# A change to a kernel

A Trainium2 kernel in Tile for eight cores. Each change is traced through the code before it is run; then its result is given, and at the end why.

## The inputs

From the reference program:

~~~python
kernel_name = 'mk_adj_ffn_d1_adj_r2_de0d4d'
~~~

The reference program's inputs, by name, type and shape, before any split over the cores:

~~~text
x: bfloat16 [4096, 128]
adj: bfloat16 [4096, 4096]
L0_gnn_neigh_W: bfloat16 [128, 128]
L0_gnn_lin_W: bfloat16 [128, 256]
L0_ffn_ln1_w: bfloat16 [128]
L0_ffn_ln2_w: bfloat16 [128]
L0_ffn_wq: bfloat16 [128, 128]
L0_ffn_wk: bfloat16 [64, 128]
L0_ffn_wv: bfloat16 [64, 128]
L0_ffn_wo: bfloat16 [128, 128]
L0_ffn_router_w: bfloat16 [8, 128]
L0_ffn_w1: bfloat16 [8, 341, 128]
L0_ffn_w2: bfloat16 [8, 128, 341]
L0_ffn_w3: bfloat16 [8, 341, 128]
~~~

## The kernel

This version passes the check below. Parts that the changes do not touch are left out, as marked.

~~~python
import numpy as np
from contextlib import ExitStack
import concourse.bass as bass
import concourse.tile as tile
from concourse import mybir
from concourse.masks import make_identity
BF = mybir.dt.bfloat16
F32 = mybir.dt.float32
FR = mybir.dt.float32r
I32 = mybir.dt.int32
ACTF = mybir.ActivationFunctionType
OP = mybir.AluOpType
AX = mybir.AxisListType
N = 4096
C = 128
NT = 512
HD = 32
NE = 8
HID = 341
GROUPS = [list(range(8))]
SUB = [(0, 114), (114, 114), (228, 113)]
def input_shard_spec():
    return {}
def _tables():
# ... lines 25 to 29 left out
    for r in range(8):
        cs[r, :, 0, :] = np.tile(cos[r::8].T, (4, 1))
        cs[r, :, 1, :] = np.tile(sin[r::8].T, (4, 1))
# ... lines 33 to 39 left out
def kernel(tc, ins, outs):
# ... lines 41 to 47 left out
    def rsqrt(pool, v, n, tag):
        it = pool.tile([128, n], I32, tag=tag + "i", name=tag + "i")
        y = pool.tile([128, n], F32, tag=tag + "y", name=tag + "y")
        h = pool.tile([128, n], F32, tag=tag + "h", name=tag + "h")
        t = pool.tile([128, n], F32, tag=tag + "t", name=tag + "t")
# ... lines 53 to 56 left out
        for _ in range(2):
# ... lines 58 to 62 left out
            eng.scalar_tensor_tensor(y[:], t[:], 1.5, y[:], op0=OP.add, op1=OP.mult)
        return y
    with ExitStack() as es:
        cp = es.enter_context(tc.sbuf_pool(name="const", bufs=1))
        wk_ = es.enter_context(tc.sbuf_pool(name="work", bufs=2))
        ident = cp.tile([128, 128], BF, name="ident")
        ident32 = cp.tile([128, 128], F32, name="ident32")
        maskf = cp.tile([128, 17], F32, name="maskf")
        ln1 = cp.tile([128, 1], BF, name="ln1")
        ln2 = cp.tile([128, 1], BF, name="ln2")
        ln1f = cp.tile([128, 1], F32, name="ln1f")
        ln2f = cp.tile([128, 1], F32, name="ln2f")
        W1T = cp.tile([128, NE * HID + 1], BF, name="W1T")
        W3T = cp.tile([128, NE * HID + 1], BF, name="W3T")
        W2T = cp.tile([114, 24, C], BF, name="W2T")
        WoA = cp.tile([64, 4, 130], F32, name="WoA")
        RwT = cp.tile([128, 8], F32, name="RwT")
        Qst = cp.tile([97, 4, NT + 48], FR, name="Qst")
        snd = [cp.tile([128, 384], FR, name=f"snd{i}") for i in range(2)]
        x1 = cp.tile([128, 4, C], F32, name="x1")
        xnr = cp.tile([128, 4, C], F32, name="xnr")
        KG = [cp.tile([128, 8, 384], FR, name="KG0"), None]
        gp = tc.sbuf_pool(name="gnnB", bufs=1)
        gpe = gp.__enter__()
        ga = tc.sbuf_pool(name="gnnA", bufs=1, side="right")
        gae = ga.__enter__()
        nw = gpe.tile([128, C], BF, name="nw")
        lw = gpe.tile([128, 2 * C], BF, name="lw")
        wq = gpe.tile([128, C], BF, name="wq")
        wkv = gpe.tile([128, C], BF, name="wkv")
        wo = gpe.tile([128, C], BF, name="wo")
        rw = gpe.tile([8, C], BF, name="rw")
        xo = gpe.tile([128, 4, C], BF, name="xo")
        WqT = gpe.tile([128, 2, C], FR, name="WqT")
        WkT = gpe.tile([128, 2, C], FR, name="WkT")
        WvT = gpe.tile([128, C], FR, name="WvT")
        L1T = gpe.tile([128, C], F32, name="L1T")
        L2T = gpe.tile([128, C], F32, name="L2T")
        nwc = gpe.tile([128, C], F32, name="nwc")
        MM = gpe.tile([128, 129], F32, name="MM")
        cs = gpe.tile([128, 2, NT], F32, name="cs")
        w1n = gpe.tile([128, 22, C], BF, name="w1n")
        w3n = gpe.tile([128, 22, C], BF, name="w3n")
        w2n = gpe.tile([128, NE, HID + 1], BF, name="w2n")
        xzf = gpe.tile([128, 4, C], F32, name="xzf")
        fo = gpe.tile([128, 4, C], F32, name="fo")
        foS = gpe.tile([128, 4, C], FR, name="foS")
        foT = gpe.tile([128, 4, C], F32, name="foT")
        fA = gae.tile([128, 32, C], FR, name="fA")
        adj_t = [gae.tile([128, N], BF, name=f"adj{b}") for b in range(4)]
# ... lines 113 to 117 left out
        def load_adj(b):
            for hf in range(2):
                nc.sync.dma_start(
                    out=adj_t[b][:, 2048 * hf:2048 * hf + 2048],
                    in_=adjv[bass.ds(pid, 1), b, :, 2048 * hf:2048 * hf + 2048].rearrange("o p j -> (o p) j"))
# ... lines 123 to 128 left out
        nc.scalar.dma_start(out=ln2[:], in_=ins["L0_ffn_ln2_w"].rearrange("(p o) -> p o", o=1))
        make_identity(nc, ident[:])
        nc.gpsimd.memset(foS[:, :, 127:128].bitcast(F32), 1.0)
        gate = gpe.tile([1, 4], F32, name="gate")
        nwl = gpe.tile([128, 1], F32, name="nwl")
        nc.gpsimd.tensor_copy(nwl[:], nw[:, 127:128])
        nc.gpsimd.tensor_scalar(nwc[:], nw[:], nwl[:, 0:1], 0.0, op0=OP.subtract, op1=OP.add)
        nc.gpsimd.tensor_copy(MM[:, 128:129], ident[:, 127:128])
        nc.gpsimd.memset(Qst[:, :, NT:].bitcast(F32), 0.0)
        chk = cp.tile([128, 20], F32, name="chk")
        ones1 = cp.tile([128, 1], F32, name="ones1")
        flag = cp.tile([1, 1], I32, name="flag")
        nc.gpsimd.memset(ones1[:], 1.0)
        nc.gpsimd.tensor_copy(ident32[:], ident[:])
        nc.gpsimd.memset(WoA[:], 0.0)
        nc.gpsimd.memset(WoA[32:33, :, 128:129], 1.0)
        nc.gpsimd.memset(w2n[:, :, HID:HID + 1], 0.0)
        nc.gpsimd.memset(W1T[:, NE * HID:], 0.0)
        nc.gpsimd.memset(W3T[:, NE * HID:], 0.0)
        st = gpe.tile([128, 4, 6], F32, name="st")
        for b in range(4):
            nc.vector.bn_stats(st[:, b, :], xo[:, b, :])
        me, mo, ve, vo = st[:, :, 1], st[:, :, 4], st[:, :, 2], st[:, :, 5]
        dm = gpe.tile([128, 4], F32, name="dm")
        mean = gpe.tile([128, 4], F32, name="mean")
        var = gpe.tile([128, 4], F32, name="var")
        nc.vector.tensor_tensor(dm[:], me, mo, op=OP.subtract)
        nc.vector.tensor_tensor(var[:], ve, vo, op=OP.add)
        nc.vector.tensor_tensor(mean[:], me, mo, op=OP.add)
# ... lines 158 to 182 left out
        for b in range(4):
            nc.vector.tensor_scalar(fo[:, b, :], xo[:, b, :], mean[:, b:b + 1], rs[:, b:b + 1],
                                    op0=OP.subtract, op1=OP.mult)
        nc.gpsimd.tensor_copy(ln1f[:], ln1[:])
        nc.gpsimd.tensor_copy(ln2f[:], ln2[:])
        pp = tc.psum_pool(name="psA", bufs=2)
        ppe = pp.__enter__()
        def bank():
            return ppe.tile([128, 512], F32, tag="mi", name="mi", bufs=3)
        def trbank():
            return ppe.tile([128, 1024], BF, tag="tr", name="tr", bufs=3)
        ats = {}
        nev = [0]
        def T(P, g, i):
            if i == 0:
                ats[P, g] = gae.tile([128, 8, 2, 128], FR, tag="at", name="at", bufs=5)
            at = ats[P, g]
            pt = trbank()
            av = adj_t[2 * P + i][:].rearrange("t (b p r) -> t r b p", b=4, r=8)
            for m in range(8):
                k = 8 * g + m
                nc.tensor.transpose(pt[:, 128 * m:128 * m + 128], av[:, k // 4, k % 4, :], ident[:])
            src = pt[:].rearrange("p (a b) -> p a b", a=8)
            if P == 0 and nev[0] % 2 == 1:
                nc.vector.tensor_copy(at[:, :, i, :], src)
            else:
                nc.scalar.copy(at[:, :, i, :], src)
            nev[0] += 1
        pAs = {}
        def M(P, g):
            if g == 0:
                pAs[P] = ppe.tile([128, 512], F32, tag="A", name="pA", bufs=2)
            at = ats.pop((P, g))
            for m in range(8):
                k = 8 * g + m
                nc.tensor.matmul(pAs[P][:, 0:256], lhsT=fA[:, k, :], rhs=at[:, m].rearrange("p i t -> p (i t)"),
                                 start=(k == 0), stop=(k == 31))
        def smalls1():
            p = trbank()
            nc.tensor.transpose(p[:, 0:128], lw[:, 0:128], ident[:])
            nc.tensor.transpose(p[:, 128:256], lw[:, 128:256], ident[:])
            nc.scalar.copy(L1T[:], p[:, 0:128])
            nc.scalar.copy(L2T[:], p[:, 128:256])
            pm = bank()
            nc.tensor.matmul(pm[:, 0:128], lhsT=nwc[:], rhs=L2T[:], start=True, stop=True)
            nc.scalar.copy(MM[:, 0:128], pm[:, 0:128])
        def smalls2():
# ... lines 230 to 243 left out
            for o in range(2):
                nc.scalar.copy(WvT[:, 64 * o:64 * o + 64], p[:, 192:256])
        def smalls3():
            p = trbank()
            nc.tensor.transpose(p[:, 0:128], wo[:], ident[:])
            nc.tensor.transpose(p[0:128, 128:136], rw[:], ident[0:8, 0:8])
            for h in range(4):
                nc.scalar.copy(WoA[0:32, h, 0:128], p[32 * h:32 * h + 32, 0:128])
            nc.scalar.copy(RwT[:], p[:, 128:136])
        def ownf1():
            p = bank()
            for b in range(4):
                nc.tensor.transpose(p[:, 128 * b:128 * b + 128], fo[:, b, :], ident32[:])
            nc.scalar.copy(foT[:].rearrange("p b c -> p (b c)"), p[:])
        def ownf2():
            pz = bank()
            for b in range(4):
                nc.tensor.matmul(pz[:, 128 * b:128 * b + 128], lhsT=foT[:, b, :], rhs=L1T[:], start=True, stop=True)
            nc.vector.tensor_tensor(xzf[:].rearrange("p b c -> p (b c)"), xo[:].rearrange("p b c -> p (b c)"), pz[:], op=OP.add)
        ATs = {}
        def evac_A(P):
            ATs[P] = wk_.tile([128, 2, 128], F32, tag="AT", name="AT")
            nc.vector.tensor_copy(ATs[P][:].rearrange("p i t -> p (i t)"), pAs.pop(P)[:, 0:256])
        def chain(P, qfirst):
            bs = (2 * P, 2 * P + 1)
            AT = ATs[P]
# ... lines 270 to 273 left out
            rd = wk_.tile([128, 2], F32, tag="rd", name="rd")
            nc.vector.tensor_scalar(rd[:], pzv[:, :, 128], 1.0, None, op0=OP.add)
            nc.vector.reciprocal(rd[:], rd[:])
            s6 = wk_.tile([128, 2, 6], F32, tag="s6", name="s6")
            mv = wk_.tile([128, 2, 2], F32, tag="mv", name="mv")
            va = wk_.tile([128, 2, 2], F32, tag="va", name="va")
# ... lines 280 to 288 left out
            hb = wk_.tile([128, 2, C], F32, tag="hb", name="hb")
# ... lines 290 to 297 left out
            hT = wk_.tile([128, 2, 256], FR, tag="hT", name="hT")
# ... lines 299 to 301 left out
            def proj(dst, w):
                for l in range(2):
                    nc.tensor.matmul(dst, lhsT=w, rhs=hT[:, l, :], start=(l == 0), stop=(l == 1))
            yield
            tb = slice(256 * P, 256 * P + 256)
            def kpart():
# ... lines 308 to 315 left out
                t1 = wk_.tile([128, 256], F32, tag="t1", name="t1", bufs=1)
                t2 = wk_.tile([128, 256], F32, tag="t2", name="t2", bufs=1)
# ... lines 318 to 323 left out
                for g in range(2):
                    ls = slice(64 * g + 32, 64 * g + 64)
                    nc.vector.tensor_tensor(sd[ls], t1[ls], sd[ls].bitcast(F32), op=OP.subtract)
            def qpart():
                pq = bank()
# ... lines 329 to 331 left out
                q1 = wk_.tile([128, 256], F32, tag="q1", name="q1", bufs=1)
                q2 = wk_.tile([128, 256], F32, tag="q2", name="q2", bufs=1)
                qh = wk_.tile([128, 256], FR, tag="qh", name="qh", bufs=1)
                nc.vector.tensor_tensor(q1[:], pqv[:, 0, :], cs[:, 0, tb], op=OP.mult)
                nc.vector.tensor_tensor(q2[:], pqv[:, 1, :], cs[:, 1, tb], op=OP.mult)
                nc.vector.tensor_tensor(q1[:], q1[:], q2[:], op=OP.add)
                nc.vector.tensor_copy(qh[:], q1[:])
                for h in range(4):
                    hs = slice(32 * h, 32 * h + 32)
                    nc.vector.tensor_tensor(Qst[64:96, h, tb], q1[hs, :], qh[hs, :].bitcast(F32), op=OP.subtract)
                    nc.scalar.copy(Qst[0:32, h, tb], qh[hs, :].bitcast(F32))
                    nc.gpsimd.tensor_copy(Qst[32:64, h, tb], qh[hs, :].bitcast(F32))
            for f in ((qpart, kpart) if qfirst else (kpart, qpart)):
                f()
                yield
        wprep = []
        for (t, TT) in ((w1n, W1T), (w3n, W3T)):
            for g in range(3):
                def f(t=t, TT=TT, g=g):
                    nk = min(8, 22 - 8 * g)
                    pw = trbank()
                    for m in range(nk):
                        nc.tensor.transpose(pw[:, 124 * m:124 * m + 124], t[0:124, 8 * g + m, :], ident[0:124, 0:124])
                    dst = TT[:, 0:NE * HID].rearrange("c (p k) -> c k p", k=22)[:, 8 * g:8 * g + nk, :]
                    nc.scalar.copy(dst, pw[:, 0:124 * nk].rearrange("c (k p) -> c k p", p=124))
                wprep.append(f)
        for g in range(3):
            def f(g=g):
                pw = trbank()
                for m in range(8):
                    u = 8 * g + m
                    e, j = divmod(u, 3)
                    o, n = SUB[j]
                    nc.tensor.transpose(pw[0:114, 128 * m:128 * m + 128], w2n[:, e, o:o + 114], ident[:])
                nc.scalar.copy(W2T[:, 8 * g:8 * g + 8, :].rearrange("p a b -> p (a b)"), pw[0:114, :])
            wprep.append(f)
        def gather(i):
            with tc.collective(replica_groups=GROUPS, shared_outs=[KG[i][:]], sems=1) as cc:
                (recv,) = cc.sems
                inc = cc.remote_dma_broadcast_einops(KG[i][:], snd[i][:], remote_sem=recv,
                                                     repeat="R p f -> S p R f")
                cc.wait_inc(recv, inc, acquire=[KG[i][:]])
        man = tc.manual_schedule(engines={mybir.EngineType.PE})
        man.__enter__()
# ... lines 376 to 389 left out
        T(1, 1, 0)
        ch = chain(0, False)
        next(ch)
        T(1, 2, 0)
        T(1, 3, 0)
# ... lines 395 to 397 left out
        T(1, 2, 1)
        M(1, 1)
        T(1, 3, 1)
        next(ch)
        M(1, 2)
        next(ch)
        M(1, 3)
        evac_A(1)
        gather(0)
        ga.__exit__(None, None, None)
        ap_ = es.enter_context(tc.sbuf_pool(name="att", bufs=1, side="right", reuse_waits="tile"))
        KG[1] = ap_.tile([128, 8, 384], FR, name="KG1")
        Vst = ap_.tile([128, 32, 2, 64], FR, name="Vst")
        KV = ap_.tile([97, 2, 32, 128], FR, name="KV")
        VR = ap_.tile([128, 32, 128], BF, name="VR")
        nc.gpsimd.memset(Vst[:, :, :, 32:64].bitcast(F32), 1.0)
        def relayout(i, c0, c1, e0, e1):
            for g in range(2):
                src = KG[i][:, :, 0:256].rearrange("p r (c i) -> p c r i", i=16)
                kd = KV[:, g, 16 * i:16 * i + 16, :].rearrange("p c (r i) -> p c r i", i=16)
                e0(kd[0:64, c0:c1], src[64 * g:64 * g + 64, c0:c1])
                e1(kd[64:96, c0:c1], src[64 * g:64 * g + 32, c0:c1])
        def vlayout(i, eng):
            vs = KG[i][:, :, 256:384].bitcast(BF).rearrange("p r (c i) -> p c r i", i=16)
            vd = VR[:, 16 * i:16 * i + 16, :].rearrange("p c (r i) -> p c r i", i=16)
            eng(vd, vs)
        def vsum(pv, c0):
            src = pv.rearrange("p c (l g d) -> p c l g d", l=2, g=2)
            tmp = wk_.tile([128, 8, 2, 32], F32, tag="vt", name="vt")
            nc.vector.tensor_copy(tmp[:], src[:, :, 0])
            nc.vector.tensor_tensor(Vst[:, c0:c0 + 8, :, 0:32], tmp[:], src[:, :, 1], op=OP.add)
        ch1 = chain(1, True)
        next(ch1)
        next(ch)
        smalls3()
        for f in wprep[0:5]:
            f()
        next(ch1)
        next(ch1)
        relayout(0, 0, 4, nc.scalar.copy, nc.scalar.copy)
        vlayout(0, nc.vector.tensor_copy)
        next(ch1)
        gather(1)
        for hf in range(2):
            pt = trbank()
            pv8 = pt[:].rearrange("p (c w) -> p c w", c=8)
            for c in range(8):
                nc.tensor.transpose(pv8[:, c, :], VR[:, 8 * hf + c, :], ident[:])
            vsum(pv8, 8 * hf)
        relayout(0, 4, 16, nc.vector.tensor_copy, nc.gpsimd.tensor_copy)
        for f in wprep[5:]:
            f()
        man.__exit__(None, None, None)
        pp.__exit__(None, None, None)
        gp.__exit__(None, None, None)
        al = es.enter_context(tc.sbuf_pool(name="attL", bufs=1, reuse_waits="tile"))
        every = [al.tile([128, 8, 256], BF, name=f"every{i}") for i in range(2)]
        scale = float(1.0 / np.sqrt(np.float32(HD)))
        acc = [al.tile([128, 2, C], F32, name=f"acc{i}") for i in range(2)]
        acp = [al.tile([128, 2, C], F32, name=f"acp{i}") for i in range(2)]
        flatT = [al.tile([128, 256], BF, name=f"flatT{i}") for i in range(2)]
        wgt = [al.tile([128, 2, 8], F32, name=f"wgt{i}") for i in range(2)]
        olT = [al.tile([64, 4, 256], F32, name=f"olT{i}") for i in range(2)]
        x2s = [al.tile([128, 2, C], F32, name=f"x2{i}") for i in range(2)]
        def post_z(hf, b, alloc):
            x2 = x2s[hf]
            rl = chk[:, 8 * hf:8 * hf + 8].rearrange("p (b h) -> p b h", b=2)
            if True:
                for g in range(2):
                    z = alloc[0]()
                    zv = z[:].rearrange("p (i w) -> p i w", i=2)
                    for i in range(2):
                        h = 2 * g + i
                        nc.tensor.matmul(zv[:, i, 0:129], lhsT=olT[hf][:, h, 128 * b:128 * b + 128], rhs=WoA[:, h, 0:129],
                                         start=True, stop=True)
                    nc.vector.reciprocal(rl[:, b, 2 * g:2 * g + 2], zv[:, :, 128])
                    for i in range(2):
                        h = 2 * g + i
                        nc.vector.scalar_tensor_tensor(x2[:, b, :], zv[:, i, 0:128], rl[:, b, h:h + 1],
                                                       xnr[:, 2 * hf + b, :] if h == 0 else x2[:, b, :], op0=OP.mult, op1=OP.add)
            yield
        def post(hf, alloc, tanh):
            bs = slice(2 * hf, 2 * hf + 2)
            x2 = x2s[hf]
            nc.gpsimd.tensor_tensor(acc[hf][:], x1[:, bs, :], x2[:], op=OP.add)
            sq = wk_.tile([128, 2, C], F32, tag="sq", name="sq", bufs=1)
            ssq = chk[:, 16 + 2 * hf:18 + 2 * hf]
            for b in range(2):
                nc.vector.scalar_tensor_tensor(sq[:, b, :], x2[:, b, :], 1.0, x2[:, b, :], op0=OP.mult, op1=OP.mult,
                                               accum_out=ssq[:, b:b + 1])
            nc.vector.tensor_scalar(ssq, ssq, 1.0 / 128, 1e-6, op0=OP.mult, op1=OP.add)
            rr = rsqrt(wk_, ssq, 2, "rc")
            fl = wk_.tile([128, 2, C], F32, tag="fl", name="fl", bufs=1)
            for b in range(2):
                nc.vector.tensor_scalar(fl[:, b, :], x2[:, b, :], rr[:, b:b + 1], None, op0=OP.mult)
            for _ in range(4):
                yield
            pf = alloc[0]()
            for b in range(2):
                nc.tensor.transpose(pf[:, 128 * b:128 * b + 128], fl[:, b, :], ident32[:])
            fT = wk_.tile([128, 256], F32, tag="fT", name="fT", bufs=1)
            nc.vector.tensor_scalar(fT[:], pf[:, 0:256], ln2f[:, 0:1], None, op0=OP.mult)
            nc.vector.tensor_copy(flatT[hf][:], fT[:])
            yield
            pl = alloc[0]()
            plv = pl[:, 0:16].rearrange("p (b e) -> p b e", b=2)
            for b in range(2):
                nc.tensor.matmul(plv[:, b, :], lhsT=fT[:, 128 * b:128 * b + 128], rhs=RwT[:], start=True, stop=True)
            mx = wk_.tile([128, 2], F32, tag="mx", name="mx")
            lg = wk_.tile([128, 2, 8], F32, tag="lg", name="lg")
            t8 = wk_.tile([128, 2, 8], F32, tag="t8", name="t8")
            bc = lambda t: t.unsqueeze(2).to_broadcast([128, 2, 8])
            nc.vector.tensor_reduce(mx[:], plv, axis=AX.X, op=OP.max)
            nc.vector.tensor_tensor(lg[:], plv, bc(mx[:]), op=OP.subtract)
            yield
            yield
            if tanh:
                nc.scalar.activation(lg[:], lg[:], ACTF.Tanh, scale=0.5)
                nu = wk_.tile([128, 2, 8], F32, tag="nu", name="nu")
                nc.vector.tensor_scalar(nu[:], lg[:], 1.0, None, op0=OP.add)
                nc.vector.tensor_scalar(lg[:], lg[:], -1.0, 1.0, op0=OP.mult, op1=OP.add)
                nc.vector.reciprocal(lg[:], lg[:])
                nc.vector.tensor_tensor(lg[:], lg[:], nu[:], op=OP.mult)
            else:
                nc.scalar.activation(lg[:], lg[:], ACTF.Exp)
            zs = wk_.tile([128, 2], F32, tag="zs", name="zs")
            nc.vector.tensor_reduce(zs[:], lg[:], axis=AX.X, op=OP.add)
            nc.vector.reciprocal(zs[:], zs[:])
            nc.vector.tensor_tensor(lg[:], lg[:], bc(zs[:]), op=OP.mult)
            for b in range(2):
                nc.vector.max(t8[:, b, :], lg[:, b, :])
            den = wk_.tile([128, 2], F32, tag="den", name="den")
            msk = wk_.tile([128, 2, 8], F32, tag="msk", name="msk")
            nc.vector.scalar_tensor_tensor(den[:], t8[:, :, 0], 1e-9, t8[:, :, 1], op0=OP.add, op1=OP.add)
            nc.vector.tensor_tensor(msk[:], lg[:], t8[:, :, 1:2].to_broadcast([128, 2, 8]), op=OP.is_ge)
            nc.vector.reciprocal(den[:], den[:])
            nc.vector.tensor_tensor(lg[:], lg[:], msk[:], op=OP.mult)
            nc.vector.tensor_tensor(wgt[hf][:], lg[:], bc(den[:]), op=OP.mult)
            yield
        posts = []
        alloc = [None]
        def step_posts():
            if posts:
                if next(posts[0], 1) == 1:
                    posts.pop(0)
        with tc.psum_pool(name="psS", bufs=2, reuse_waits="tile") as pp:
            O = [[pp.tile([128, 512], F32, tag=f"O{g}{q}", name=f"O{g}{q}", bufs=1) for q in range(2)] for g in range(2)]
            Ov = [[O[g][q][0:64, :].rearrange("p (h t) -> p h t", h=2) for q in range(2)] for g in range(2)]
            xn_ = [0]
            def xalloc():
                xn_[0] ^= 1
                return pp.tile([128, 512], F32, tag=f"O{xn_[0]}0", name="xb", bufs=1)
            alloc[0] = xalloc
            def vprep(i):
                S = pp.tile([128, 2, 512], F32, tag="S", name="pvt")
                Sb = S[:].rearrange("p a w -> p (a w)").bitcast(BF).rearrange("p (c w) -> p c w", w=128)
                for c in range(16):
                    nc.tensor.transpose(Sb[:, c, :], VR[:, 16 * i + c, :], ident[:])
                for hf in range(2):
                    vsum(Sb[:, 8 * hf:8 * hf + 8, :], 16 * i + 8 * hf)
            items = [(c, 1, g) for c in range(16) for g in range(2)]
            items += [(c, 2, g) for c in range(16, 24, 2) for g in range(2)]
            items += [(c, 4, g) for c in range(24, 32, 4) for g in range(2)]
            def emit_S(it):
                c0, m, g = it
                S = pp.tile([128, 2, 512], F32, tag="S", name="S")
                n = NT - 16 * c0
                Sv = S[:].rearrange("p a w -> p (a w)").rearrange("p (d h w) -> p d h w", d=m, h=2)
                for d in range(m):
                    q0 = 16 * (c0 + d)
                    if m == 1:
                        for i in range(2):
                            nc.tensor.matmul(Sv[:, 0, i, 0:n], lhsT=KV[0:96, g, c0, :], rhs=Qst[0:96, 2 * g + i, q0:q0 + n],
                                             start=True, stop=True)
                    else:
                        nc.tensor.matmul(Sv[:, d, :, 0:n], lhsT=KV[0:96, g, c0 + d, :], rhs=Qst[0:96, 2 * g:2 * g + 2, q0:q0 + n],
                                         start=True, stop=True)
                return Sv
            def emit_exp(it, Sv):
                c0, m, g = it
                n = NT - 16 * c0
                P = al.tile([128, 1024], FR, tag="P", name="P", bufs=4)
                Pv = P[:].rearrange("p (d h w) -> p d h w", d=m, h=2)
                nc.scalar.activation(Pv[:, :, :, 0:n].rearrange("p d h w -> p (d h) w"),
                                     Sv[:, :, :, 0:n].rearrange("p d h w -> p (d h) w"), ACTF.Exp, scale=scale)
                mask_P(Pv, m)
                return Pv
            def mask_P(Pv, m):
                Pd = Pv[:, :, :, 0:16].rearrange("p d h w -> p (d h) w")
                nc.vector.scalar_tensor_tensor(Pd, Pd.bitcast(F32), 1e30, maskf[:, 0:16].unsqueeze(1).to_broadcast([128, 2 * m, 16]),
                                               op0=OP.min, op1=OP.mult)
            def emit_PV(it, Pv):
                c0, m, g = it
                n = NT - 16 * c0
                for d in range(m):
                    c = c0 + d
                    V = Vst[:, c, g, :]
                    if c < 16:
                        n0 = 256 - 16 * c
                        nc.tensor.matmul(Ov[g][1][:, :, 0:256], lhsT=V, rhs=Pv[:, 0, :, n0:n],
                                         start=(c == 0), stop=False, skip_group_check=True)
                        nc.tensor.matmul(Ov[g][0][:, :, 16 * c:256], lhsT=V, rhs=Pv[:, 0, :, 0:n0],
                                         start=(c == 0), stop=(c == 15), skip_group_check=True)
                    else:
                        nc.tensor.matmul(Ov[g][1][:, :, 16 * c - 256:256], lhsT=V, rhs=Pv[:, d, :, 0:n - 16 * d],
                                         start=False, stop=(c == 31), skip_group_check=True)
            def evac_ol(q, j0, j1):
                for g in range(2):
                    nc.vector.tensor_copy(olT[q][:, 2 * g:2 * g + 2, j0:j1], Ov[g][q][:, :, j0:j1])
            S_ = {0: emit_S(items[0])}
            S_[1] = emit_S(items[1])
            for i, it in enumerate(items):
                Pv = emit_exp(it, S_.pop(i))
                if i == 10:
                    relayout(1, 0, 16, nc.vector.tensor_copy, nc.gpsimd.tensor_copy)
                    vlayout(1, nc.vector.tensor_copy)
                if i == 16:
                    vprep(1)
                if i + 2 < len(items):
                    S_[i + 2] = emit_S(items[i + 2])
                if i > 0:
                    emit_PV(items[i - 1], prevP)
                prevP = Pv
                done = items[i - 1][0] + items[i - 1][1] - 1 if i > 0 and items[i - 1][2] == 1 else 0
                if done == 15:
                    evac_ol(0, 0, 256)
                    posts += [post_z(0, 0, alloc), post_z(0, 1, alloc), post(0, alloc, False)]
                elif done == 23:
                    evac_ol(1, 0, 128)
                    posts.append(post_z(1, 0, alloc))
                else:
                    step_posts()
            emit_PV(items[-1], prevP)
            evac_ol(1, 128, 256)
            posts += [post_z(1, 1, alloc), post(1, alloc, True)]
            npre = len(posts) - 2
        res = cp.tile([128, 4, C], BF, name="res")
        ov = out.rearrange("(b p r) c -> p b r c", b=4, p=128, r=8)
        with tc.psum_pool(name="psM", bufs=6, reuse_waits="tile") as pp:
            def ab():
                return pp.tile([128, 512], F32, tag="ab", name="ab")
            alloc[0] = ab
            ybs = {}
            def W2(hf, u, hh, k):
                e, j = divmod(u, 3)
                n = SUB[j][1]
                if j == 0:
                    ybs[e] = pp.tile([128, 512], F32, tag="y", name="yb", bufs=2)
                yb = ybs[e]
                for b in range(2):
                    nc.tensor.matmul(yb[:, 128 * b:128 * b + 128], lhsT=hh[0:n, k, 128 * b:128 * b + 128],
                                     rhs=W2T[0:n, u, :], start=(j == 0 and b == 0), stop=(j == 2),
                                     skip_group_check=True)
                if j == 2:
                    if e % 2 == 0:
# ... lines 653 to 655 left out
                    else:
                        ysc = acp[hf] if e == 1 else al.tile([128, 2, C], F32, tag="ysc", name="ysc", bufs=2)
# ... lines 658 to 663 left out
            def moe(hf):
                pend = []
                for pr_ in range(12):
# ... lines 667 to 674 left out
                    sa = al.tile([114, 512], BF, tag="sa", name="sa", bufs=3)
                    nc.scalar.activation(sa[:], pa[0:114, :], ACTF.Silu)
                    hh = al.tile([114, 2, 256], BF, tag="hh", name="hh", bufs=4)
# ... lines 678 to 689 left out
            def check_flag():
                g1 = wk_.tile([128, 20], F32, tag="g1", name="g1")
                ct = wk_.tile([128, 1], F32, tag="ct", name="ct")
                nc.vector.tensor_scalar(g1[:], chk[:], 1e-33, None, op0=OP.is_ge)
                nc.vector.scalar_tensor_tensor(g1[:], chk[:], 1e30, g1[:], op0=OP.is_le, op1=OP.mult, accum_out=ct[:])
                pc = ab()
                nc.tensor.matmul(pc[0:1, 0:1], lhsT=ct[:], rhs=ones1[:], start=True, stop=True)
                nc.vector.tensor_copy(flag[:], pc[0:1, 0:1])
                yield
            def true_max_rows():
                dti = al.tile([128, 1024], I32, tag="P", name="dti", bufs=4)
                nc.gpsimd.iota(dti[:], pattern=[[128, 8], [1, 8], [8, 16]], base=0, channel_multiplier=-8)
                neg = al.tile([128, 1024], F32, tag="P", name="neg", bufs=4)
                nc.vector.tensor_copy(neg[:], dti[:])
                nc.vector.tensor_scalar(neg[:], neg[:], maskf[:, 16:17], -1e30, op0=OP.is_gt, op1=OP.mult)
                nc.gpsimd.memset(KV[96:97].bitcast(F32), 1.0)
                for h in range(4):
                    for b in range(4):
                        mxg = wk_.tile([128, 8], F32, tag="mxg", name="mxg")
                        ng = 2 * b + 2
                        for q in range(ng):
                            S = ab()
                            nc.tensor.matmul(S[:], lhsT=Qst[0:96, h, 128 * b:128 * b + 128],
                                             rhs=KV[0:96, h // 2, 4 * q:4 * q + 4, :].rearrange("p c k -> p (c k)"),
                                             start=True, stop=True)
                            if q >= 2 * b:
                                o = 512 * (q - 2 * b)
                                Sm = al.tile([128, 1024], F32, tag="P", name="Sm", bufs=4)
                                nc.vector.tensor_tensor(Sm[:, 0:512], S[:], neg[:, o:o + 512], op=OP.add)
                                nc.vector.tensor_reduce(mxg[:, q:q + 1], Sm[:, 0:512], axis=AX.X, op=OP.max)
                            else:
                                nc.vector.tensor_reduce(mxg[:, q:q + 1], S[:], axis=AX.X, op=OP.max)
                        mxr = wk_.tile([128, 1], F32, tag="mxr", name="mxr")
                        nc.vector.tensor_reduce(mxr[:], mxg[:, 0:ng], axis=AX.X, op=OP.max)
                        pr = ab()
                        nc.tensor.matmul(pr[0:1, 0:128], lhsT=mxr[:], rhs=ident32[:], start=True, stop=True)
                        nc.vector.tensor_scalar(Qst[96:97, h, 128 * b:128 * b + 128], pr[0:1, 0:128], -1.0, None, op0=OP.mult)
            def safe_attention():
                Oa = [[ab() for q in range(2)] for g in range(2)]
                for g in range(2):
                    for q in range(2):
                        Ov[g][q] = Oa[g][q][0:64, :].rearrange("p (h t) -> p h t", h=2)
                for c in range(32):
                    for g in range(2):
                        n = NT - 16 * c
                        P = al.tile([128, 1024], FR, tag="P", name="P2", bufs=4)
                        Pv = P[:].rearrange("p (d h w) -> p d h w", d=1, h=2)
                        for i in range(2):
                            S = pp.tile([128, 512], F32, tag="y", name="S2", bufs=2)
                            nw_ = max(n, 64)
                            nc.tensor.matmul(S[:, 0:nw_], lhsT=KV[:, g, c, :], rhs=Qst[:, 2 * g + i, 16 * c:16 * c + nw_],
                                             start=True, stop=True)
                            nc.scalar.activation(Pv[:, 0, i, 0:n], S[:, 0:n], ACTF.Exp, scale=scale)
                        mask_P(Pv, 1)
                        emit_PV((c, 1, g), Pv)
                for q in range(2):
                    evac_ol(q, 0, 256)
            posts.append(check_flag())
            for hf in range(2):
                moe(hf)
                if hf == 0:
                    bad = nc.values_load(flag[0:1, 0:1], min_val=0, max_val=2560)
                    with tc.If(bad < 2560, preferred_fallthrough_block=False):
                        true_max_rows()
                        safe_attention()
                        posts += [post_z(q, b, alloc) for q in range(2) for b in range(2)]
                        posts += [post(0, alloc, False), post(1, alloc, False)]
                        while posts:
                            step_posts()
                        moe(0)
# ... lines 760 to 768 left out
~~~

## The check

Each version is built for the chip and then run in the instruction-level simulator with its race detector on. The run must end, and the outputs must be finite and agree with the reference within bounds. A version can fail by a data race, a semaphore race, a deadlock, NaN or inf, wrong values, a read of memory that it has not written, or a refusal by the build. The simulator fills memory that was never written with NaN and refuses most reads of bytes that still belong to an earlier tile. Tile gives a tile its slot at its first write; tiles of one tag take their slots in the order in which the code first writes them, while other ready work may be reordered; a deadlock over slots is found when the kernel is built.

## Change 1, to the kernel above

~~~diff
--- before.py
+++ after.py
@@ -81,9 +81,8 @@
         snd = [cp.tile([128, 384], FR, name=f"snd{i}") for i in range(2)]
         x1 = cp.tile([128, 4, C], F32, name="x1")
         xnr = cp.tile([128, 4, C], F32, name="xnr")
-        KG = [cp.tile([128, 8, 384], FR, name="KG0"), None]
-        gp = tc.sbuf_pool(name="gnnB", bufs=1)
-        gpe = gp.__enter__()
+        KG = [cp.tile([128, 8, 384], FR, name="KG")] * 2
+        gpe = es.enter_context(tc.sbuf_pool(name="gnnB", bufs=1))
         ga = tc.sbuf_pool(name="gnnA", bufs=1, side="right")
         gae = ga.__enter__()
         nw = gpe.tile([128, C], BF, name="nw")
@@ -187,10 +186,12 @@
         nc.gpsimd.tensor_copy(ln2f[:], ln2[:])
         pp = tc.psum_pool(name="psA", bufs=2)
         ppe = pp.__enter__()
+        bankf = [lambda: ppe.tile([128, 512], F32, tag="mi", name="mi", bufs=3),
+                 lambda: ppe.tile([128, 1024], BF, tag="tr", name="tr", bufs=3)]
         def bank():
-            return ppe.tile([128, 512], F32, tag="mi", name="mi", bufs=3)
+            return bankf[0]()
         def trbank():
-            return ppe.tile([128, 1024], BF, tag="tr", name="tr", bufs=3)
+            return bankf[1]()
         ats = {}
         nev = [0]
         def T(P, g, i):
@@ -395,21 +396,23 @@
         T(1, 0, 1)
         T(1, 1, 1)
         M(1, 0)
+        next(ch)
         T(1, 2, 1)
         M(1, 1)
         T(1, 3, 1)
         next(ch)
+        gather(0)
         M(1, 2)
-        next(ch)
         M(1, 3)
         evac_A(1)
-        gather(0)
+        smalls3()
+        man.__exit__(None, None, None)
+        pp.__exit__(None, None, None)
         ga.__exit__(None, None, None)
         ap_ = es.enter_context(tc.sbuf_pool(name="att", bufs=1, side="right", reuse_waits="tile"))
-        KG[1] = ap_.tile([128, 8, 384], FR, name="KG1")
         Vst = ap_.tile([128, 32, 2, 64], FR, name="Vst")
         KV = ap_.tile([97, 2, 32, 128], FR, name="KV")
-        VR = ap_.tile([128, 32, 128], BF, name="VR")
+        VR = ap_.tile([128, 16, 128], BF, name="VR")
         nc.gpsimd.memset(Vst[:, :, :, 32:64].bitcast(F32), 1.0)
         def relayout(i, c0, c1, e0, e1):
             for g in range(2):
@@ -419,37 +422,13 @@
                 e1(kd[64:96, c0:c1], src[64 * g:64 * g + 32, c0:c1])
         def vlayout(i, eng):
             vs = KG[i][:, :, 256:384].bitcast(BF).rearrange("p r (c i) -> p c r i", i=16)
-            vd = VR[:, 16 * i:16 * i + 16, :].rearrange("p c (r i) -> p c r i", i=16)
+            vd = VR[:].rearrange("p c (r i) -> p c r i", i=16)
             eng(vd, vs)
         def vsum(pv, c0):
             src = pv.rearrange("p c (l g d) -> p c l g d", l=2, g=2)
             tmp = wk_.tile([128, 8, 2, 32], F32, tag="vt", name="vt")
             nc.vector.tensor_copy(tmp[:], src[:, :, 0])
             nc.vector.tensor_tensor(Vst[:, c0:c0 + 8, :, 0:32], tmp[:], src[:, :, 1], op=OP.add)
-        ch1 = chain(1, True)
-        next(ch1)
-        next(ch)
-        smalls3()
-        for f in wprep[0:5]:
-            f()
-        next(ch1)
-        next(ch1)
-        relayout(0, 0, 4, nc.scalar.copy, nc.scalar.copy)
-        vlayout(0, nc.vector.tensor_copy)
-        next(ch1)
-        gather(1)
-        for hf in range(2):
-            pt = trbank()
-            pv8 = pt[:].rearrange("p (c w) -> p c w", c=8)
-            for c in range(8):
-                nc.tensor.transpose(pv8[:, c, :], VR[:, 8 * hf + c, :], ident[:])
-            vsum(pv8, 8 * hf)
-        relayout(0, 4, 16, nc.vector.tensor_copy, nc.gpsimd.tensor_copy)
-        for f in wprep[5:]:
-            f()
-        man.__exit__(None, None, None)
-        pp.__exit__(None, None, None)
-        gp.__exit__(None, None, None)
         al = es.enter_context(tc.sbuf_pool(name="attL", bufs=1, reuse_waits="tile"))
         every = [al.tile([128, 8, 256], BF, name=f"every{i}") for i in range(2)]
         scale = float(1.0 / np.sqrt(np.float32(HD)))
@@ -541,96 +520,120 @@
                 if next(posts[0], 1) == 1:
                     posts.pop(0)
         with tc.psum_pool(name="psS", bufs=2, reuse_waits="tile") as pp:
-            O = [[pp.tile([128, 512], F32, tag=f"O{g}{q}", name=f"O{g}{q}", bufs=1) for q in range(2)] for g in range(2)]
-            Ov = [[O[g][q][0:64, :].rearrange("p (h t) -> p h t", h=2) for q in range(2)] for g in range(2)]
-            xn_ = [0]
-            def xalloc():
-                xn_[0] ^= 1
-                return pp.tile([128, 512], F32, tag=f"O{xn_[0]}0", name="xb", bufs=1)
-            alloc[0] = xalloc
+            O = [[None, None], [None, None]]
+            Ov = [[None, None], [None, None]]
+            def open_O(q):
+                for g in range(2):
+                    O[g][q] = pp.tile([128, 512], F32, tag=f"O{g}{q}", name=f"O{g}{q}", bufs=1)
+                    Ov[g][q] = O[g][q][0:64, :].rearrange("p (h t) -> p h t", h=2)
+            def mbank(tags):
+                n_ = [0]
+                def f(dt=F32):
+                    n_[0] ^= 1
+                    return pp.tile([128, 512 if dt == F32 else 1024], dt, tag=tags[n_[0]], name="xb", bufs=1)
+                return f
+            early, late = mbank(("O01", "O11")), mbank(("O00", "O10"))
+            alloc[0] = late
+            bankf[:] = [early, lambda: early(BF)]
             def vprep(i):
-                S = pp.tile([128, 2, 512], F32, tag="S", name="pvt")
-                Sb = S[:].rearrange("p a w -> p (a w)").bitcast(BF).rearrange("p (c w) -> p c w", w=128)
-                for c in range(16):
-                    nc.tensor.transpose(Sb[:, c, :], VR[:, 16 * i + c, :], ident[:])
                 for hf in range(2):
-                    vsum(Sb[:, 8 * hf:8 * hf + 8, :], 16 * i + 8 * hf)
-            items = [(c, 1, g) for c in range(16) for g in range(2)]
-            items += [(c, 2, g) for c in range(16, 24, 2) for g in range(2)]
-            items += [(c, 4, g) for c in range(24, 32, 4) for g in range(2)]
+                    pt = bankf[1]()
+                    pv8 = pt[:].rearrange("p (c w) -> p c w", c=8)
+                    for c in range(8):
+                        nc.tensor.transpose(pv8[:, c, :], VR[:, 8 * hf + c, :], ident[:])
+                    vsum(pv8, 16 * i + 8 * hf)
+            def diag(hf):
+                b = 16 * hf
+                cm = [(b + c, 2) for c in range(0, 8, 2)] + [(b + c, 4) for c in range(8, 16, 4)]
+                return [(hf, c, m, g) for (c, m) in cm for g in range(2)]
+            items = diag(0)
+            nA = len(items)
+            items += [(1, c, 2, g) for c in range(0, 16, 2) for g in range(2)]
+            items += diag(1)
+            def span(hf, c):
+                lo = max(0, c - 16 * hf) * 16
+                return lo, 256 - lo
             def emit_S(it):
-                c0, m, g = it
+                hf, c0, m, g = it
                 S = pp.tile([128, 2, 512], F32, tag="S", name="S")
-                n = NT - 16 * c0
                 Sv = S[:].rearrange("p a w -> p (a w)").rearrange("p (d h w) -> p d h w", d=m, h=2)
                 for d in range(m):
-                    q0 = 16 * (c0 + d)
-                    if m == 1:
-                        for i in range(2):
-                            nc.tensor.matmul(Sv[:, 0, i, 0:n], lhsT=KV[0:96, g, c0, :], rhs=Qst[0:96, 2 * g + i, q0:q0 + n],
-                                             start=True, stop=True)
-                    else:
-                        nc.tensor.matmul(Sv[:, d, :, 0:n], lhsT=KV[0:96, g, c0 + d, :], rhs=Qst[0:96, 2 * g:2 * g + 2, q0:q0 + n],
-                                         start=True, stop=True)
+                    lo, _ = span(hf, c0 + d)
+                    n = span(hf, c0)[1]
+                    q0 = 256 * hf + lo
+                    nc.tensor.matmul(Sv[:, d, :, 0:n], lhsT=KV[0:96, g, c0 + d, :], rhs=Qst[0:96, 2 * g:2 * g + 2, q0:q0 + n],
+                                     start=True, stop=True)
                 return Sv
             def emit_exp(it, Sv):
-                c0, m, g = it
-                n = NT - 16 * c0
+                hf, c0, m, g = it
+                n = span(hf, c0)[1]
                 P = al.tile([128, 1024], FR, tag="P", name="P", bufs=4)
                 Pv = P[:].rearrange("p (d h w) -> p d h w", d=m, h=2)
                 nc.scalar.activation(Pv[:, :, :, 0:n].rearrange("p d h w -> p (d h) w"),
                                      Sv[:, :, :, 0:n].rearrange("p d h w -> p (d h) w"), ACTF.Exp, scale=scale)
-                mask_P(Pv, m)
+                if c0 >= 16 * hf:
+                    mask_P(Pv, m)
                 return Pv
             def mask_P(Pv, m):
                 Pd = Pv[:, :, :, 0:16].rearrange("p d h w -> p (d h) w")
                 nc.vector.scalar_tensor_tensor(Pd, Pd.bitcast(F32), 1e30, maskf[:, 0:16].unsqueeze(1).to_broadcast([128, 2 * m, 16]),
                                                op0=OP.min, op1=OP.mult)
             def emit_PV(it, Pv):
-                c0, m, g = it
-                n = NT - 16 * c0
+                hf, c0, m, g = it
                 for d in range(m):
                     c = c0 + d
-                    V = Vst[:, c, g, :]
-                    if c < 16:
-                        n0 = 256 - 16 * c
-                        nc.tensor.matmul(Ov[g][1][:, :, 0:256], lhsT=V, rhs=Pv[:, 0, :, n0:n],
-                                         start=(c == 0), stop=False, skip_group_check=True)
-                        nc.tensor.matmul(Ov[g][0][:, :, 16 * c:256], lhsT=V, rhs=Pv[:, 0, :, 0:n0],
-                                         start=(c == 0), stop=(c == 15), skip_group_check=True)
-                    else:
-                        nc.tensor.matmul(Ov[g][1][:, :, 16 * c - 256:256], lhsT=V, rhs=Pv[:, d, :, 0:n - 16 * d],
-                                         start=False, stop=(c == 31), skip_group_check=True)
+                    lo, n = span(hf, c)
+                    nc.tensor.matmul(Ov[g][hf][:, :, lo:256], lhsT=Vst[:, c, g, :], rhs=Pv[:, d, :, 0:n],
+                                     start=(c == 0), stop=(c == 16 * hf + 15), skip_group_check=True)
             def evac_ol(q, j0, j1):
                 for g in range(2):
                     nc.vector.tensor_copy(olT[q][:, 2 * g:2 * g + 2, j0:j1], Ov[g][q][:, :, j0:j1])
-            S_ = {0: emit_S(items[0])}
-            S_[1] = emit_S(items[1])
+            next(ch)
+            ch1 = chain(1, True)
+            next(ch1)
+            relayout(0, 0, 4, nc.scalar.copy, nc.gpsimd.tensor_copy)
+            vlayout(0, nc.vector.tensor_copy)
+            vprep(0)
+            relayout(0, 4, 16, nc.vector.tensor_copy, nc.gpsimd.tensor_copy)
+            open_O(0)
+            S_ = {0: emit_S(items[0]), 1: emit_S(items[1])}
+            prevP = None
             for i, it in enumerate(items):
+                if i == nA:
+                    for _ in ch1:
+                        pass
+                    open_O(1)
+                    bankf[:] = [late, lambda: late(BF)]
                 Pv = emit_exp(it, S_.pop(i))
-                if i == 10:
+                if i in (1, 3, 5):
+                    next(ch1)
+                if i == 5:
+                    gather(1)
+                if i == nA + 4:
                     relayout(1, 0, 16, nc.vector.tensor_copy, nc.gpsimd.tensor_copy)
                     vlayout(1, nc.vector.tensor_copy)
-                if i == 16:
+                if i == nA + 8:
                     vprep(1)
                 if i + 2 < len(items):
                     S_[i + 2] = emit_S(items[i + 2])
                 if i > 0:
                     emit_PV(items[i - 1], prevP)
                 prevP = Pv
-                done = items[i - 1][0] + items[i - 1][1] - 1 if i > 0 and items[i - 1][2] == 1 else 0
-                if done == 15:
+                if i == nA:
                     evac_ol(0, 0, 256)
                     posts += [post_z(0, 0, alloc), post_z(0, 1, alloc), post(0, alloc, False)]
-                elif done == 23:
+                elif i > nA + 8 and i % 2 == 0 and wprep:
+                    wprep.pop(0)()
+                elif i > 0 and items[i - 1] == (1, 22, 2, 1):
                     evac_ol(1, 0, 128)
                     posts.append(post_z(1, 0, alloc))
                 else:
                     step_posts()
             emit_PV(items[-1], prevP)
             evac_ol(1, 128, 256)
+            while wprep:
+                wprep.pop(0)()
             posts += [post_z(1, 1, alloc), post(1, alloc, True)]
-            npre = len(posts) - 2
         res = cp.tile([128, 4, C], BF, name="res")
         ov = out.rearrange("(b p r) c -> p b r c", b=4, p=128, r=8)
         with tc.psum_pool(name="psM", bufs=6, reuse_waits="tile") as pp:
@@ -741,7 +744,12 @@
                                              start=True, stop=True)
                             nc.scalar.activation(Pv[:, 0, i, 0:n], S[:, 0:n], ACTF.Exp, scale=scale)
                         mask_P(Pv, 1)
-                        emit_PV((c, 1, g), Pv)
+                        for hf in range(2):
+                            w0 = 256 * hf - 16 * c
+                            if w0 + 256 > 0:
+                                lo = max(0, -w0)
+                                nc.tensor.matmul(Ov[g][hf][:, :, lo:256], lhsT=Vst[:, c, g, :], rhs=Pv[:, 0, :, w0 + lo:w0 + 256],
+                                                 start=(c == 0), stop=(c == 16 * hf + 15), skip_group_check=True)
                 for q in range(2):
                     evac_ol(q, 0, 256)
             posts.append(check_flag())
~~~

### Trace

1. The diff in order.
 - `KG = [cp.tile(..., name="KG")] * 2`: one 12288-byte receive buffer serves both gathers.
 - `gnnB` moves into `es`, so it stays open to the end.
 - `bankf` makes `bank`/`trbank` switchable.
 - The PE prologue: the `next(ch)` calls and `gather(0)` move earlier, `smalls3()` moves up, and `psA` closes before attention.
 - `VR` shrinks to 16 blocks, and `vlayout` drops the `16 * i` offset.
 - The block with `ch1`, `wprep`, `gather(1)` and `relayout(0,..)` is removed and spread over the attention loop.
 - `psS`: `open_O`, `mbank`, tags O00/O10 (late) and O01/O11 (early), a new `items` list, new `emit_S`/`emit_PV`.
 - `safe_attention` gets its own PV matmuls.

2. Chain stages. The old code calls `next(ch)` four times and `next(ch1)` four times without a default, with `gather(1)` after the fourth. Three yields are printed (after `proj`, and one per part). Fewer than four would raise StopIteration; more would send `snd[1]` before its `kpart`. So exactly one yield is hidden. In the new order, `ch` calls one, two and three end with `kpart`, then `gather(0)`; the fourth is in psS and runs `qpart`. For `ch1`: the call before the loop, then i=1, 3, 5; the last runs `kpart`, then `if i == 5: gather(1)`. `snd[1]` is written before the send by those lines.

3. Shared KG. Does gather 1 overwrite KG while gather 0 is being read? Locally, `relayout(0, 0, 4..)`, `vlayout(0..)` and `relayout(0, 4, 16..)` all precede i=5 in the code, and `shared_outs=[KG[i][:]]` names the same tile, so Tile sees the write after reads. For peers, the collective has ready signals that its peers wait for. This depends on that handshake covering the reused tile; nothing printed contradicts it.

4. VR reuse. `vlayout(0)`, then `vprep(0)` reads blocks 0..15 as `8 * hf + c`; `vlayout(1)` at i=16 overwrites, and `vprep(1)` at i=20 reads. `vsum(pv8, 16 * i + 8 * hf)` fills Vst 0..15, then 16..31. The order is tracked on one tile, so this closes.

5. The item list by hand. `diag(0)`: cm = (0,2),(2,2),(4,2),(6,2),(8,4),(12,4), times two g, gives 12, so nA=12. The middle part, c=0..14 step 2, has 16 items, indices 12..27. `diag(1)`: (16,2),(18,2),(20,2),(22,2) at indices 28..35, then (24,4),(28,4) at 36..39. There are 40 items.

6. Scores. At c0=8, m=4, n=128: each d has 2×128 columns, four d fill 1024. At d=3, lo=176 and q0+n=304; the extra columns stay inside Qst's 560. Those of hf=0 that run past 256 are not read by PV, which takes `Pv[:, d, :, 0:n]` with its own n=80. For c=12, d=3: lo=240, n=64, up to 304 again. Qst columns 256..304 need `ch1`'s `qpart` at i=3 or earlier. `emit_S` of items[8] (c0=8, d=3) is issued at i=6, after i=3. For c0=6, d=1: lo=112, n=160, q0+n=272, items[6] emitted at i=4, also after the `next(ch1)` at i=3. For c0=4, d=1: lo=80, n=192, up to 272, items[4] emitted at i=2. That is before `qpart` at i=3.

7. Is that a read of unwritten Qst bytes? For m=2 the span uses `n = span(hf, c0)[1]`. At c0=0, d=1: q0=16, n=256, so columns 16..272 are read by `emit_S(items[0])`, before the loop. Columns 256..271 come only from `qpart` of P=1 (`tb = slice(256 * P, ...)`), which has not been called. The printed memset is `Qst[:, :, NT:]`, columns 512 onward only. So `Qst[0:96, 2 * g:2 * g + 2, 16:272]` reads 16 columns per head that no printed line has written yet. The old last columns were covered by the padding of 48 past NT; the new halves have no padding at 256. The left-out lines touch Qst only where hidden; the printed writer for these columns is `ch1`'s `qpart`, three loop trips later in code order. This read happens on any schedule, because Tile takes a later write as one that must follow the read.

8. The exp then runs on these scores in `Sv[:, :, :, 0:n]` with n=256, so the unwritten values reach P at d=1, columns 240..255. PV reads only 0:240, so they might never reach an output; but the matmul's operand read itself is of unwritten bytes.

9. PSUM tags. `early` holds O01/O11 until i=12; `for _ in ch1` ends its users, then `open_O(1)` takes them, O01 first written at i=13 by `emit_PV(items[12])`, O11 at i=14 by `emit_PV(items[13])`. `late` on O00/O10 follows `evac_ol(0, 0, 256)` at i=12. How many banks a chain stage holds at once is partly left out.

10. Branches at the end of the loop. `wprep` has 6+3=9 entries. The test `i > nA + 8 and i % 2 == 0 and wprep` fires at i=22, 24, ..., 38. The next test, `items[i - 1] == (1, 22, 2, 1)`, needs item index 35, so i=36. By i=34 seven entries are popped and two remain, so i=36 takes the `wprep` branch. `evac_ol(1, 0, 128)` and `posts.append(post_z(1, 0, alloc))` never run.

11. Consequence: after the loop only `evac_ol(1, 128, 256)` and `post_z(1, 1, alloc)` run. `x2s[1][:, 0, :]` has no writer, and `post(1, alloc, True)` begins with `nc.gpsimd.tensor_tensor(acc[hf][:], x1[:, bs, :], x2[:], ...)`, which reads it. `chk[:, 8:12]` is also unwritten, and `check_flag` reads it. The repair in `safe_attention` comes after `check_flag` and after `post(1)`, so it closes nothing.

12. Space: `gnnB` (about 36 KiB) now coexists with `att` (52 KiB) and `attL` (about 48 KiB). With const near 48 KiB that is about 184 KiB, and the printed `work` tags add about 21. Hidden tags stop the total from being formed against the 208 KiB of the Trainium skill's SBUF page, so a refusal stays possible but unproved.

13. Weighing: two certain reads of bytes without a writer, Qst columns 256..271 in the first score matmuls, and later half one's first block in `x2s[1]`. Both hold on every schedule; the second would also spoil the output. NaN would be the symptom if the read itself were let through. The forecast is a read of unwritten memory, with space as the lesser risk.

Verdict before the run: it reads memory that it has not written, or goes out of bounds (chance of passing: 3 in 100).

### Result

The version read memory that it had not written, or went out of bounds.

~~~text
concourse.bass_interp.WorkerFailure: Worker process crashed during simulation: 1 (exit code 1), 2 (exit code 1), 3 (exit code 1), 4 (exit code 1), 5 (exit code 1), 6 (exit code 1), 8 (exit code 1)
Worker 1 raised RuntimeError: Attempt to read data for sbuf tensor Qst_114 (id: 18) accessed memory that's partially uninitialized
(The other workers' errors are in this exception's `raised`, and on stderr.)
~~~

## Trying a fix

Steps 6 and 7 name it: `Qst_114` is `Qst`, partially uninitialized in columns 256 up to 303 before `qpart` of `ch1`. A memset supplies padding while keeping the early start. Steps 10 and 11 name the second unwritten read, `x2s[1]`, cured by testing item 35 before `wprep`.

~~~diff
--- before.py
+++ after.py
@@ -135,4 +135,5 @@
         nc.gpsimd.tensor_copy(MM[:, 128:129], ident[:, 127:128])
         nc.gpsimd.memset(Qst[:, :, NT:].bitcast(F32), 0.0)
+        nc.gpsimd.memset(Qst[:, :, 256:304].bitcast(F32), 0.0)
         chk = cp.tile([128, 20], F32, name="chk")
         ones1 = cp.tile([128, 1], F32, name="ones1")
@@ -623,9 +624,9 @@
                     evac_ol(0, 0, 256)
                     posts += [post_z(0, 0, alloc), post_z(0, 1, alloc), post(0, alloc, False)]
-                elif i > nA + 8 and i % 2 == 0 and wprep:
-                    wprep.pop(0)()
                 elif i > 0 and items[i - 1] == (1, 22, 2, 1):
                     evac_ol(1, 0, 128)
                     posts.append(post_z(1, 0, alloc))
+                elif i > nA + 8 and i % 2 == 0 and wprep:
+                    wprep.pop(0)()
                 else:
                     step_posts()
~~~

The widest overhang ends at 176 + 128 = 304, so the memset covers every early score read; those columns reach no PV operand, and `qpart` overwrites them later. At i=36 the evacuation now runs, and the trailing loop takes the one `wprep` entry left after i=38. No tile is added, and the simulation had already started, so space was accepted. The shared `KG` handshake and hidden chain lines remain the main risk. Chance of passing: 82 in 100.

The patched version passed the check.

The passing run confirms the two hunks together; it was not run on a chip. The `Qst` memset removes the unwritten read that the message reports and keeps the early start. For the outputs it changes nothing, since no PV operand takes the extra columns: there it only satisfies the check. The second hunk changes what the program does. Before `qpart`, score reads end at column 271; the ends up to 303 come from later items. The swapped branches restore the evacuation at i=36; `chk[:, 8:12]` gains its writer too. Neither hunk was tested alone.

## Why change 1 failed

The deciding rule comes from the stated check and the message: a matmul operand is refused if it holds unwritten bytes, even where the result is unused. Before the change, `qpart` had written both halves before the first score matmul, and the overrun past 512 met the zeroed padding.

On a chip this read would do no harm by the code: its extra scores land in columns 240..255 of d=1, and `emit_PV` takes `0:240` (not run).

The trace in hindsight. Steps 6 and 7 decided it: 16:272 against columns 256..271, with `qpart` at i=3. Step 8's tentative "might never reach an output" holds by the code, since PV uses its own n.

Step 13's "the second would also spoil the output" and step 11's "closes nothing" go too far as to the output, though the unwritten reads would still come first: a `chk` value outside 1e-33 to 1e30 brings the flag under 2560, and the `If` branch then runs `post_z` and `post` again for both halves.

Step 10's second fault is real in the printed code, though no run shows it: i=36 takes the `wprep` branch. The patched version tests `items[i - 1] == (1, 22, 2, 1)` first. That one could harm a chip: unless the unwritten `chk` or `x2s[1]` bytes happen to trip `check_flag`, the stale `x2s[1][:, 0, :]` goes on into the output.

The space doubt of step 12 is settled: the version built and reached simulation. Step 3's shared `KG` passed too, in the simulator. Step 2's one hidden yield is an inference; step 9 rests partly on left-out lines.

To carry over. When one wide loop is split into halves and items still share the first block's width, check the last column each sub-block reads against what is written or zero-padded by then, at the new boundary as well as at the end.
